# A change to a kernel

A Trainium2 kernel in raw Bass. Each change is traced through the code before it is run; then its result is given, and at the end why.

## The inputs

The reference program's inputs, by name, type and shape:

~~~text
x: float32 [6250, 256]
src: int32 [106250]
dst: int32 [106250]
edge_attr_16: float32 [106250, 16]
edge_attr_4: float32 [106250, 4]
edge_attr_64: float32 [106250, 64]
L0_gnn_W_up0: float32 [64, 64]
L0_gnn_W_up1: float32 [64, 64]
L0_gnn_M1: float32 [16, 64]
L0_gnn_M2: float32 [64, 64]
L0_gnn_M3: float32 [64, 64]
L0_gnn_M4: float32 [64, 256]
L0_gnn_W_lin0: float32 [64, 64]
L0_gnn_W_lin1: float32 [64, 64]
L0_gnn_Wsc0: float32 [64, 64]
L0_gnn_Wsc1: float32 [64, 64]
L0_gnn_Wc0: float32 [64, 5]
L0_gnn_Wc1: float32 [64, 4]
L0_gnn_WB0: float32 [64, 64]
L0_gnn_WB1: float32 [64, 64]
L0_gnn_gamma0: float32 [64]
L0_gnn_beta0: float32 [64]
L0_gnn_gamma1: float32 [64]
L1_gnn_W_src: float32 [256, 256]
L1_gnn_gamma: float32 [256]
L1_gnn_beta: float32 [256]
L2_gnn_W: float32 [256, 256]
L2_gnn_W_e: float32 [64, 256]
L2_gnn_att_src: float32 [8, 32]
L2_gnn_att_dst: float32 [8, 32]
L2_gnn_att_edge: float32 [8, 32]
L2_gnn_bias: float32 [256]
L2_gnn_gamma: float32 [256]
L2_gnn_beta: float32 [256]
L3_gnn_W: float32 [256, 256]
L3_gnn_att_src: float32 [8, 32]
L3_gnn_att_dst: float32 [8, 32]
L3_gnn_bias: float32 [256]
L3_gnn_gamma: float32 [256]
L3_gnn_beta: float32 [256]
~~~

## The kernel

This version passes the check below. Parts that the changes do not touch are left out, as marked.

~~~python
from contextlib import ExitStack
import numpy as np
import concourse.bass as bass
from concourse import mybir
F32 = mybir.dt.float32
BF16 = mybir.dt.bfloat16
I32 = mybir.dt.int32
ALU = mybir.AluOpType
ACT = mybir.ActivationFunctionType
AX = mybir.AxisListType
DVE = mybir.EngineType.DVE
PE = mybir.EngineType.PE
ds = bass.ds
P = 128
# ... lines 15 to 21 left out
ST = ET + NT
Z = 7
SP_ = Z * P
C = 64
H, CH = 8, 32
HW = CH + 1
TW = H * HW
# ... lines 29 to 34 left out
U = 16
NB = ST // U
U2 = 8
NB2 = ST // U2
UC = 8
# ... lines 40 to 46 left out
        self.sem, self.base, self.n = sem, 0, 0
    def inc(self, ins, by=1):
# ... lines 49 to 105 left out
def later(i):
    return not isinstance(i, int) or i > 0
def reach(eng, sem, value):
    if not isinstance(value, int) or value > 0:
        eng.wait_ge(sem, value)
# ... lines 111 to 116 left out
class Projection:
    names = ["w", "fold", "st", "ag", "ep", "sq", "rc", "h", "tr", "ht", "mm", "o", "st0", "st1", "kp", "sum", "sc"]
    def __init__(self, nc, k, tag, s, es, outputs, width, split=False, att=None, self_score=False):
        self.nc, self.k, self.outputs, self.split, self.att, self.self_score = nc, k, outputs, split, att, self_score
        self.S = {n: s[tag + n] for n in self.names}
        def sb(name, shape):
            return es.enter_context(nc.sbuf_tensor(tag + name, shape, F32))
# ... lines 124 to 138 left out
        self.psT = es.enter_context(nc.psum_tensor(tag + "psT", [P, 2, 512], F32))
# ... lines 140 to 148 left out
        nc, S, b = self.nc, self.S, t % 2
# ... lines 150 to 162 left out
        nc, S, k, at = self.nc, self.S, self.k, slice(t * G, (t + 1) * G)
# ... lines 164 to 169 left out
        nc, S, k = self.nc, self.S, self.k
# ... lines 171 to 188 left out
    def copy(self, eng, n, scalar=False):
        eng.wait_ge(self.S["tr"], n + 1)
        reach(eng, self.S["mm"], n - 1)
        to, of = self.hT[:, n % 2, :, :].rearrange("p q c -> p (q c)"), self.psT[:, n % 2, 0:2 * P]
# ... lines 193 to 209 left out
        nc, S, t = self.nc, self.S, n // G
# ... lines 211 to 232 left out
        nc, S, w = self.nc, self.S, self.w
# ... lines 234 to 266 left out
def prepare(nc, k, load_weights):
# ... lines 268 to 272 left out
    with es:
        S = {n: s["prep_" + n] for n in names + soft}
        def sb(name, shape, dt=F32):
            return es.enter_context(nc.sbuf_tensor("prep_" + name, shape, dt))
# ... lines 277 to 295 left out
        tf = sb("tf", [P, Z])
# ... lines 297 to 304 left out
        use = sb("use", [P, Z])
# ... lines 306 to 316 left out
        by = sb("by", [NB, 5, U])
# ... lines 318 to 446 left out
        def _(pe):
            def turned():
# ... lines 449 to 464 left out
                nc.tensor.transpose(ps[2][:, 64:64 + NB], usew[:, :], k.ident[0:NB, 0:NB]).then_inc(S["tr"], 1)
# ... lines 466 to 481 left out
        def _(v):
# ... lines 483 to 555 left out
            nc.vector.tensor_copy(metaT[:, :], ps[1][0:4 * Z, 3 * P:4 * P]).then_inc(S["me"], 1)
# ... lines 557 to 587 left out
            nc.vector.tensor_copy(metaT2[:, :], ps[0][0:2 * Z, 0:P]).then_inc(S["me"], 1)
            project(SECOND, THIRD)
            K = U + 1
# ... lines 591 to 638 left out
def project(nc, k, tag, load_weights, weight_loads, outputs, width, split=False, att=None, self_score=False):
    names = ["w", "h", "tr", "ht", "mm", "o", "sum", "fold", "st0", "st1", "kp", "sc"]
    es, s = scope(nc, [tag + n for n in names])
    with es:
        S = {n: s[tag + n] for n in names}
        def sb(name, shape, dt=F32):
            return es.enter_context(nc.sbuf_tensor(tag + name, shape, dt))
# ... lines 646 to 656 left out
        psT = es.enter_context(nc.psum_tensor(tag + "psT", [P, 2, 512], F32))
# ... lines 658 to 710 left out
        def _(pe):
# ... lines 712 to 714 left out
            def turn(t, b):
# ... lines 716 to 719 left out
                ins.then_inc(S["tr"], 1)
            def multiply(t, b):
# ... lines 722 to 730 left out
                ins.then_inc(S["mm"], 1)
# ... lines 732 to 737 left out
        def _(v):
# ... lines 739 to 756 left out
            def copy(t, b):
                v.wait_ge(S["tr"], t + 1)
                reach(v, S["mm"], t - 1)
                nc.vector.tensor_copy(hT[:, b, :, :].rearrange("p q c -> p (q c)"),
                                      psT[:, b, 0:2 * P]).then_inc(S["ht"], 1)
# ... lines 762 to 769 left out
            if att:
                c = Count(S["sc"])
                def step(ins):
                    c.inc(ins)
                    v.wait_ge(c.sem, c.value())
# ... lines 775 to 785 left out
def aggregate(nc, k, tag, w_e, att_edge):
# ... lines 787 to 789 left out
    with es:
        S = {n: s[tag + n] for n in names + ["gat0", "gat1", "gat2", "gat3"]}
        def sb(name, shape, dt=F32):
            return es.enter_context(nc.sbuf_tensor(tag + name, shape, dt))
        def pt(name, shape):
            return es.enter_context(nc.psum_tensor(tag + name, shape, F32))
        W = D + 1
        RING = 6
        NF = (ET + EU - 1) // EU
        idx = [sb(f"idx{b}", [P, U2], I32) for b in range(4)]
        rows = [sb(f"rows{b}", [P, U2, W]) for b in range(4)]
        sel = [sb(f"sel{b}", [P, U2, P]) for b in range(4)]
# ... lines 802 to 808 left out
        psA = pt("psA", [P, RING, 512])
# ... lines 810 to 846 left out
        def _(g):
            def gather(t, c, i, left):
                b, n = c % 4, turns(c, i)
                g.wait_ge(i_sem[b], n * 16 + 16)
                if later(n):
                    g.wait_ge(S["mm"], (t - 3) * U2)
                g.sem_inc(S["go"], 1)
# ... lines 854 to 859 left out
        def _(pe):
            def turn(t, b, n):
                pe.wait_ge(f_sem[b], n * 16 + (32 if isinstance(t, int) and t == NF - 1 else 16))
# ... lines 863 to 871 left out
            def multiply(t, c, i, left):
# ... lines 873 to 875 left out
                pe.wait_ge(S["sel"], t + 1)
                pe.wait_ge(r_sem[b], n * per + per)
                for u in range(U2):
                    reach(pe, S["acc"], t * U2 + (u + 1 - RING))
                    nc.tensor.matmul(psA[:, (c * U2 + u) % RING, 0:W], sel[b][:, u, :], rows[b][:, u, :], start=True,
                                     stop=True).then_inc(S["mm"], 1)
# ... lines 882 to 887 left out
        def _(a):
            def leave(t, b, n):
                a.wait_ge(S["ft"], t + 1)
                reach(a, S["em"], t - 3)
                nc.scalar.activation(fT[:, b, :], psF[:, :], ACT.Copy).then_inc(S["fe"], 1)
# ... lines 893 to 901 left out
            def one_hot(t, b):
# ... lines 903 to 908 left out
                nc.scalar.activation(sel[b][:, :, :], sel[b][:, :, :], ACT.Relu, bias=k.ones[:, 0:1], scale=-1.0
                                     ).then_inc(S["sel"], 1)
# ... lines 911 to 923 left out
        def _(v):
            for b in range(4):
                nc.vector.memset(rows[b][:, :, D:], 1.0).then_inc(S["cl"], 1)
            nc.vector.memset(k.acc[:, :, :], 0.0).then_inc(S["cl"], 1)
# ... lines 928 to 937 left out
            def add(t, c, i, left):
                _, at = nc.values_load_multi_w_load_instructions(
                    k.node_tile[0:1, ds(t * U2, U2)], engines=[DVE], min_val=0, max_val=NT - 1,
                    skip_runtime_bounds_check_because="made in prepare() from counts of at most NT - 1")
                for u in range(U2):
                    v.wait_ge(S["mm"], t * U2 + (u + 1))
                    if u == 0 and isinstance(t, int) and t == 0:
                        v.wait_ge(S["cl"], 5)
                    else:
                        v.wait_ge(S["acc"], t * U2 + u)
                    to = wide(k.acc[:, ds(at[u], 1), :])
                    nc.vector.tensor_tensor(to, to, psA[:, (c * U2 + u) % RING, 0:W], ALU.add).then_inc(S["acc"], 1)
            eras(v, add)
            v.wait_ge(S["acc"], ST)
            nc.vector.tensor_copy(k.deg[:, :], k.acc[:, :, D]).then_inc(S["deg"], 1)
            v.wait_ge(S["deg"], 1)
def convolve(nc, k, tag):
# ... lines 955 to 960 left out
    with es:
        S = {n: s[tag + n] for n in names + gats}
        def sb(name, shape, dt=F32):
            return es.enter_context(nc.sbuf_tensor(tag + name, shape, dt))
        def pt(name, shape):
            return es.enter_context(nc.psum_tensor(tag + name, shape, F32))
# ... lines 967 to 969 left out
        rows = [sb(f"rows{b}", [P, 2, 4, D]) for b in range(2)]
        sel = [sb(f"sel{b}", [P, UC, P]) for b in range(2)]
# ... lines 972 to 983 left out
        psT = pt("psT", [P, 2, 2, 2, D])
        psA = pt("psA", [P, 2, 2, D])
# ... lines 986 to 1026 left out
        def _(g):
            for w in (m1, m2, m3):
                g.memset(w[:], 0.0).then_inc(S["wf"], 1)
            def gather(t, b, i):
                g.wait_ge(i_sem[b], i * 16 + 16)
                for m in range(2):
                    if later(i):
                        g.wait_ge(S["x"], t * 2 + (m - 3))
                    g.sem_inc(S["go"], 1)
# ... lines 1036 to 1041 left out
        def _(a):
            def stage(q, t, b):
# ... lines 1044 to 1049 left out
                to = (rT, r1, r2, r3)[q][b]
                nc.scalar.activation(to[:, :], psM[:, b, 0:P] if q == 0 else psM[:, b, :],
                                     ACT.Copy if q == 0 else ACT.Silu).then_inc(S[("rx", "a1", "a2", "a3")[q]], 1)
            def spread(t, b, i, m):
                if m == 0:
                    a.wait_ge(ls_sem[b], i * 16 + 16)
                a.wait_ge(g_sem[b][m], i * 64 + 64)
                reach(a, S["msg"], t * 2 + (m - 1))
                for n in range(4):
                    row = rows[b][:, m, place(n), :].rearrange("p (k c) -> p k c", c=C)
                    for x in range(3):
                        ins = nc.scalar.activation(z[:, m, place(n), 1 + x:5 + x:3, :], row[:, 0:2 + x:1 + x, :],
                                                   ACT.Copy, scale=sh[b][:, 4 * m + n, 1 + x:2 + x])
                ins.then_inc(S["z"], 1)
            def scale(t, b, i, m):
                if m == 0:
                    a.wait_ge(S["sel"], t + 1)
# ... lines 1067 to 1100 left out
        def _(pe):
# ... lines 1102 to 1108 left out
            def layer(q, t, b):
                before, out = (("rx", "m1"), ("a1", "m2"), ("a2", "m3"))[q - 1]
                pe.wait_ge(S[before], t + 1)
# ... lines 1112 to 1119 left out
            def last_layer(t, b, m):
# ... lines 1121 to 1123 left out
                for q in range(2):
                    for u in range(2):
                        half = slice(u * C, u * C + C)
# ... lines 1127 to 1129 left out
            def multiply(t, b, m):
                pe.wait_ge(S["msg"], t * 2 + (m + 1))
                pe.wait_ge(S["sk"], t * 2 + (m + 1))
                for q in range(2):
# ... lines 1134 to 1143 left out
                    ins.then_inc(S["mm"], 1)
# ... lines 1145 to 1172 left out
        def _(v):
            nc.vector.memset(k.acc[:, :, 0:D], 0.0).then_inc(S["cl"], 1)
# ... lines 1175 to 1177 left out
            def select(t, b, i):
                reach(v, S["sk"], (t - 1) * 2)
                reach(v, S["mm"], (t - 1) * 4)
                nc.vector.tensor_tensor(sel[b][:, :, :], k.iota[:, :].unsqueeze(1).broadcast_to([P, UC, P]),
                                        k.dst_in[:, ds(t * UC, UC)].unsqueeze(2).broadcast_to([P, UC, P]),
                                        ALU.is_equal).then_inc(S["sel"], 1)
            def products(t, b, i, m):
# ... lines 1185 to 1201 left out
                nc.vector.tensor_tensor(pr[:, 1, :, 0, :], tp[:, :, 3, :], zs[:, :, 0, :], ALU.mult).then_inc(S["msg"], 1)
            def tiles_of(at, n):
                return nc.values_load_multi_w_load_instructions(
                    k.node_tile[0:1, ds(at, n)], engines=[DVE], min_val=0, max_val=NT - 1,
                    skip_runtime_bounds_check_because="made in prepare() from counts of at most NT - 1")[1]
            def add(t, m, at):
                for q in range(2):
                    v.wait_ge(S["mm"], t * 4 + (2 * m + q + 1))
                    for u in range(2):
                        if isinstance(t, int) and t + m + q + u == 0:
                            v.wait_ge(S["cl"], 1)
                        else:
                            v.wait_ge(S["acc"], t * UC + (4 * m + 2 * q + u))
                        to = wide(k.acc[:, ds(at[2 * q + u], 1), 0:D])
                        nc.vector.tensor_tensor(to, to, psA[:, q, u, :], ALU.add).then_inc(S["acc"], 1)
            select(0, 0, 0)
            def body(t, b, i):
                first = isinstance(t, int) and t == 0
# ... lines 1220 to 1229 left out
            v.wait_ge(S["acc"], ST)
def contract(nc, k, tag):
    names = ["w", "skip0", "skip1", "tr", "at", "lin", "a", "sq", "c", "b", "out", "o"]
    es, s = scope(nc, [tag + n for n in names])
    with es:
        S = {n: s[tag + n] for n in names}
        def sb(name, shape):
            return es.enter_context(nc.sbuf_tensor(tag + name, shape, F32))
        def pt(name, shape):
            return es.enter_context(nc.psum_tensor(tag + name, shape, F32))
# ... lines 1240 to 1246 left out
        A = sb("A", [P, 2, 4, 512])
# ... lines 1248 to 1252 left out
        psT = pt("psT", [P, 2, 512])
# ... lines 1254 to 1280 left out
        def _(pe):
            pe.wait_ge(S["w"], 16 * 12)
            def turn(g, h):
# ... lines 1284 to 1288 left out
                ins.then_inc(S["tr"], 1)
# ... lines 1290 to 1319 left out
        def _(a):
            def leave(g, h):
                a.wait_ge(S["tr"], 2 * g + h + 1)
# ... lines 1323 to 1327 left out
            def mapped(g):
                a.wait_ge(S["lin"], 2 * g + len(halves(g)))
                reach(a, S["b"], g - 1)
                rows, cols = shape(g)
# ... lines 1332 to 1342 left out
        def _(v):
            v.wait_ge(S["w"], 16 * 12)
            chain = Count(S["c"])
            def step(ins):
                chain.inc(ins)
                v.wait_ge(chain.sem, chain.value())
            def stt(out, in0, scalar, in1, op0, op1):
                return nc.vector.scalar_tensor_tensor(out=out, in0=in0, scalar=scalar, in1=in1, op0=op0, op1=op1)
            def polynomials(g):
                rows, cols = shape(g)
                b = g % 2
                a0, w, p0, p1 = A[rows, b, 0, cols], vv[rows, cols], q0[rows, cols], q1[rows, cols]
                def of(c, n):
# ... lines 1356 to 1372 left out
                stt(B[rows, b, 0, cols], w, of(c0, 2), p0, ALU.mult, ALU.add).then_inc(S["b"], 1)
# ... lines 1374 to 1392 left out
def batch_norm(nc, k, tag, gammas, betas, vectors):
# ... lines 1394 to 1397 left out
    with es:
        S = {n: s[tag + n] for n in names}
        if not vectors:
            S |= {f"g{b}": s[f"{tag}g{b}"] for b in range(2)}
        def sb(name, shape):
            return es.enter_context(nc.sbuf_tensor(tag + name, shape, F32))
# ... lines 1404 to 1463 left out
        def _(pe):
            def total(t, b, i, more):
                if not vectors:
                    pe.wait_ge(S["y"], t + 1)
                first = t == 0
                for g in range(G):
                    n = LN if t * G + g == NT - 1 else P
                    ins = nc.tensor.matmul(ps[:, 0, 0:D], k.ones[0:n, :], row(t * G + g)[0:n, :], start=first and g == 0,
                                           stop=not more and g == G - 1)
# ... lines 1473 to 1475 left out
            def total2(t, b, i, more):
                pe.wait_ge(S["sq"], t + 1)
                first = t == 0
                for g in range(G):
                    n = LN if t * G + g == NT - 1 else P
                    ins = nc.tensor.matmul(ps[:, 1, 0:D], k.ones[0:n, :], sq[0:n, b, g, :], start=first and g == 0,
                                           stop=not more and g == G - 1)
# ... lines 1483 to 1486 left out
        def _(v):
# ... lines 1488 to 1510 left out
            def center(t, b, i):
                out = k.acc[:, t * G:(t + 1) * G, 0:wd]
# ... lines 1513 to 1516 left out
            if vectors:
# ... lines 1518 to 1521 left out
                nc.vector.tensor_scalar(scale[:, C:D].rearrange("p (x c) -> p x c", x=3),
                                        std[:, 0:C].unsqueeze(1).broadcast_to([P, 3, C]),
# ... lines 1524 to 1547 left out
                    nc.vector.scalar_tensor_tensor(out=x, in0=tt[:, b], scalar=0.0, in1=x, op0=ALU.max,
                                                   op1=ALU.add).then_inc(S["x"], 1)
            for t in range(NG + 1):
                if t < NG:
                    apply(t, t % 2, t // 2)
                if t >= 1:
                    residual(t - 1, (t - 1) % 2, (t - 1) // 2)
# ... lines 1555 to 1568 stand in the diff
            return es.enter_context(nc.psum_tensor(tag + name, shape, F32))
        idx = [sb(f"idx{b}", [P, U], I32) for b in range(3)]
        rows = [sb(f"rows{b}", [P, U, RW]) for b in range(3)]
        bc = sb("bc", [P, U * P], BF16)
        ln = [sb(f"ln{b}", [HU, LW], BF16) for b in range(3)]
        LU = LW if own else LW - P
        hd = [sb(f"hd{b}", [1, HD]) for b in range(3)]
        ae = [sb(f"ae{b}", [HU, P]) for b in range(3)] if edge else None
        oneT = sb("oneT", [P, U * P], BF16)
        sel = sb("sel", [P, U, P])
        z = sb("z", [P, H, U])
        zz = sb("zz", [HU, P])
        sc = sb("sc", [HU, P])
        fwd = sb("fwd", [HU, P])
        loc = sb("loc", [HU, P])
        m1 = sb("m1", [HU, P])
        mx = sb("mx", [HU, P])
        df = sb("df", [HU, P])
        tf = sb("tf", [1, H, K])
        tb = sb("tb", [1, H, K])
        of = sb("of", [1, H, K])
        ob = sb("ob", [1, H, K])
        inc = sb("inc", [1, 2, HU])
        cin = sb("cin", [HU, 2])
        arg = sb("arg", [1, H])
        al = sb("al", [1, H])
        minus = sb("minus", [1, H])
        if own:
# ... lines 1597 to 1609 stand in the diff
                if later(i):
                    sp.wait_ge(gas[b], i * full)
                sp.dma_start(idx[b][:, :], k.src_of[:, ds(t * U, U)]).then_inc(ix[b], 16)
                reach(sp, S["oh"], t)
                sp.dma_start(bc[:, :], k.dst_rows[ds(t * U, U)].rearrange("t e -> (t e)").partition_broadcast(P)
                             ).then_inc(S["bc"], 16)
                if later(i):
                    sp.wait_ge(S["d"], t - 2)
                sp.dma_start(ln[b][:, 0:LU], k.lines[ds(t * U, U), 0:LU].unsqueeze(0).broadcast_to([H, U, LU])
                             ).then_inc(lns[b], 16)
                if edge:
# ... lines 1621 to 1627 stand in the diff
        def _(g):
# ... lines 1629 to 1636 stand in the diff
                                         ).then_inc(gas[b], 16)
            triples(g, NB, gather)
        @block.tensor
        def _(pe):
            def spread(t, b, i):
                _, at = nc.values_load_multi_w_load_instructions(
                    k.node_of[0:1, ds(t * K, U)], engines=[PE], min_val=0, max_val=NT - 1,
                    skip_runtime_bounds_check_because="made in prepare() from counts of at most NT - 1")
                pe.wait_ge(S["oh"], t + 1)
                reach(pe, S["z"], t)
# ... lines 1647 to 1676 stand in the diff
                pe.wait_ge(S["al"], t + 1)
# ... lines 1678 to 1717 stand in the diff
                ins.then_inc(S["c"], 1)
                a.wait_ge(S["c"], t * 2 + (half + 1))
                part = sel[:, u0:u0 + U // 2, :]
                nc.scalar.activation(part, part, ACT.Relu, bias=k.ones[:, 0:1], scale=-1.0).then_inc(S["sel"], 1)
            def body(t, b, i):
                if not (isinstance(t, int) and t == 0):
# ... lines 1724 to 1731 stand in the diff
                nc.scalar.activation(inc[0:1, 0, :].rearrange("o (h u) -> o h u", h=H), of[0:1, :, 0:U], ACT.Copy)
# ... lines 1733 to 1751 stand in the diff
        @block.vector
        def _(v):
            for t_, c_ in ((tb, LOW), (of, LOW), (minus, -1.0), (tf, LOW), (ob, LOW)):
                nc.vector.memset(t_[:, :] if t_ is minus else t_[:, :, :], c_).then_inc(S["init"], 1)
            nc.vector.memset(k.acc[:, :, :], 0.0).then_inc(S["init"], 1)
# ... lines 1757 to 1768 stand in the diff
                nc.vector.tensor_tensor(z[:, :, :], a_src, part[:, 0], ALU.add).then_inc(S["v"], 1)
                v.wait_ge(S["v"], t * 9 + 1)
                nc.vector.tensor_tensor(z[:, :, :], z[:, :, :], part[:, 1], ALU.add).then_inc(S["v"], 1)
                v.wait_ge(S["v"], t * 9 + 2)
                nc.vector.tensor_tensor(z[:, :, :], z[:, :, :], part[:, 2], ALU.add).then_inc(S["z"], 1)
            def within(t, b, i):
                v.wait_ge(S["zt"], t + 1)
                v.wait_ge(lns[b], i * 16 + 16)
                reach(v, S["tb"], t)
# ... lines 1778 to 1787 stand in the diff
                v.wait_ge(S["v"], t * 9 + 4)
                nc.vector.tensor_tensor_scan(fwd[:, :], ln[b][:, pen], sc[:, :], LOW, ALU.add, ALU.max
                                             ).then_inc(S["v"], 1)
                v.wait_ge(S["v"], t * 9 + 5)
                nc.vector.tensor_tensor_scan(loc[:, ::-1], ln[b][:, nextp][:, ::-1], fwd[:, ::-1], LOW, ALU.add, ALU.max
                                             ).then_inc(S["loc"], 1)
            def between(t, b, i):
                nc.vector.tensor_copy(tf[0:1, :, 0], of[0:1, :, U]).then_inc(S["v"], 1)
                v.wait_ge(hds[b], i * 16 + 16)
                v.wait_ge(S["tr"], t + 1)
                v.wait_ge(S["v"], t * 9 + 6)
                reach(v, S["cp"], t)
                def line(t_):
                    return t_[0:1, :, :].rearrange("o h u -> o (h u)")
                nc.vector.tensor_tensor_scan(line(ob)[:, ::-1], hd[b][0:1, H * K:2 * H * K][:, ::-1], line(tb)[:, ::-1],
                                             LOW, ALU.add, ALU.max).then_inc(S["v"], 1)
                nc.vector.tensor_tensor_scan(line(of), hd[b][0:1, 0:H * K], line(tf), LOW, ALU.add, ALU.max
                                             ).then_inc(S["lev"], 1)
                v.wait_ge(S["v"], t * 9 + 7)
                reach(v, S["al"], t)
                nc.vector.tensor_tensor(arg[0:1, :], tf[0:1, :, 0], ob[0:1, :, 0], ALU.subtract).then_inc(S["v"], 1)
                v.wait_ge(S["v"], t * 9 + 8)
                nc.vector.tensor_scalar(arg[0:1, :], arg[0:1, :], 0.0, hd[b][0:1, HD - 1:HD], ALU.min, ALU.mult
                                        ).then_inc(S["arg"], 1)
# ... lines 1812 to 1818 stand in the diff
                nc.vector.scalar_tensor_tensor(out=mx[:, :], in0=ln[b][:, suf], scalar=cin[:, 1:2], in1=m1[:, :],
                                               op0=ALU.add, op1=ALU.max).then_inc(S["mx"], 1)
                v.wait_ge(S["mx"], t + 1)
                if own:
                    nc.vector.tensor_tensor(me[:, :], ln[b][:, last], mx[:, :], ALU.mult)
# ... lines 1824 to 1850 stand in the diff
                    k.node_of[0:1, ds(t * K, K)], engines=[DVE], min_val=0, max_val=NT - 1,
                    skip_runtime_bounds_check_because="made in prepare() from counts of at most NT - 1")[1]
            def body(t, b, i):
                first = isinstance(t, int) and t == 0
                if first:
                    transpose_hot(0, 0, 0)
# ... lines 1857 to 1882 stand in the diff
    es, s = scope(nc, [tag + n for n in names])
    with es:
        S = {n: s[tag + n] for n in names}
        def sb(name, shape):
            return es.enter_context(nc.sbuf_tensor(tag + name, shape, F32))
        AWD = TW + (H if own else 0)
        NK = (G + 1) // 2
# ... lines 1890 to 1908 left out
        psY = es.enter_context(nc.psum_tensor(tag + "psY", [P, 2, NK, 2, D], F32))
        block = es.enter_context(nc.Block())
        sums = k.acc[:, :, 0:TW].rearrange("p n (h c) -> p n h c", c=HW)
        def group(t):
            return slice(t * G, (t + 1) * G)
        def spread(per_node, t):
            return per_node[:, group(t), :].unsqueeze(3).broadcast_to([P, G, H, CH])
        def by_head(t):
            return t.rearrange("p g (h c) -> p g h c", c=CH)
        def each(row):
            return row[:, :].unsqueeze(1).broadcast_to([P, G, D])
        @block.sync
        def _(sp):
            for n in range(2):
                sp.dma_start(bias_row[0:1, n, :], bias.unsqueeze(0)).then_inc(S["row"], 16)
# ... lines 1924 to 1939 left out
        def _(pe):
            pe.wait_ge(S["row"], 64)
            for t in range(NG):
# ... lines 1943 to 1945 left out
                for n in range(NK):
                    two = slice(2 * n, min(2 * n + 2, G))
                    w = two.stop - two.start
                    to = psY[:, t % 2, n, 0:w, :].rearrange("p g d -> p (g d)")
                    nc.tensor.matmul(to, k.ident[:, :], wide(m[:, t % 2, two, :]), start=True, stop=False)
                    nc.tensor.matmul(to, k.ident[:, :], wide(h[:, t % 2, two, :]), start=False, stop=False)
                    nc.tensor.matmul(to, k.ones[0:1, :], wide(bias_row[0:1, 0:w, :]), start=False, stop=True
                                     ).then_inc(S["y"], 1)
        @block.scalar
        def _(a):
            if own:
                a.wait_ge(S["d"], 5)
                nc.scalar.activation(ex[:, :, :, :], ex[:, :, :, :], ACT.Exp).then_inc(S["ex"], 1)
# ... lines 1959 to 1979 left out
        def _(v):
            if own:
                den = sums[:, :, :, CH]
                c = Count(S["d"])
                def step(ins):
                    c.inc(ins)
                    v.wait_ge(c.sem, c.value())
                step(nc.vector.tensor_scalar(alone[:, :], k.deg[:, :], 0.5, LOW, ALU.is_lt, ALU.mult))
                step(nc.vector.tensor_tensor(last[:, :, :], k.acc[:, :, TW:AWD], alone[:, :].unsqueeze(2).broadcast_to(
# ... lines 1989 to 1996 left out
                step(nc.vector.tensor_tensor(ex[:, :], ex[:, :], rden[:, :, :].unsqueeze(1).broadcast_to([P, 2, NT, H]),
                                             ALU.mult))
                factor = ex[:, 0]
            else:
                nc.vector.tensor_scalar(rden[:, :, :], sums[:, :, :, CH], 1e-16, None, ALU.add).then_inc(S["d"], 1)
# ... lines 2002 to 2004 left out
                factor = rden
            v.wait_ge(S["row"], 64)
            def mean(t):
                reach(v, S["y"], (t - 1) * NK)
                if own:
                    v.wait_ge(S[f"ld{t % 2}"], 16 * (t // 2 + 1))
                    nc.vector.tensor_tensor(by_head(h[:, t % 2]), mine[:, t % 2].rearrange(
                        "p g (h c) -> p g h c", c=HW)[:, :, :, 0:CH], spread(ex[:, 1], t), ALU.mult).then_inc(S["h"], 1)
                nc.vector.tensor_tensor(by_head(m[:, t % 2]), sums[:, group(t), :, 0:CH], spread(factor, t), ALU.mult
# ... lines 2014 to 2053 left out
def build(nc, ins, out):
# ... lines 2055 to 2074 left out
    with ExitStack() as es:
        def sb(name, shape, dt=F32):
            return es.enter_context(nc.sbuf_tensor(name, shape, dt))
# ... lines 2078 to 2085 left out
        k.ident = sb("ident", [P, P])
        k.ones = sb("ones", [P, P])
# ... lines 2088 to 2094 left out
        def weights0(sp, w, sem):
            for q in range(2):
                for o, n in ((0, 0 if q == 0 else 1), (1, 1)):
                    for m, name in enumerate(("W_up", "Wsc")):
                        sp.dma_start(w[o * C:(o + 1) * C, q, m * 128 + o * C:m * 128 + (o + 1) * C],
                                     w0[f"{name}{n}"]).then_inc(sem, 16)
# ... lines 2101 to 2107 left out
        def plain(sp, w, sem):
            for q in range(2):
                sp.dma_start(w[:, q, 0:D], ins["L1_gnn_W_src"][q * P:(q + 1) * P, :]).then_inc(sem, 16)
        def by_heads(name):
            def load(sp, w, sem):
                for q in range(2):
                    sp.dma_start(w[:, q, 0:TW].rearrange("p (h c) -> p h c", c=HW)[:, :, 0:CH],
                                 ins[name][q * P:(q + 1) * P, :].rearrange("p (h c) -> p h c", c=CH)).then_inc(sem, 16)
# ... lines 2116 to 2141 left out
~~~

## The check

Each version is built for the chip and then run in the instruction-level simulator with its race detector on. The run must end, and the outputs must be finite and agree with the reference within bounds. A version can fail by a data race, a semaphore race, a deadlock, NaN or inf, wrong values, a read of memory that it has not written, or a refusal by the build. The simulator fills memory that was never written with NaN and refuses most reads of bytes that still belong to an earlier tile.

## Change 1, to the kernel above

~~~diff
--- before.py
+++ after.py
@@ -1555,14 +1555,16 @@
             v.wait_ge(S["x"], NG)
 def gat(nc, k, tag, edge, own):
     names = ["ix0", "ix1", "ix2", "ln0", "ln1", "ln2", "hd0", "hd1", "hd2", "ae0", "ae1", "ae2", "bc",
-             "init", "oh", "sp", "z", "zt", "loc", "tb", "tr", "lev", "arg", "cc", "cp", "cs", "al", "A", "rs", "d", "dt", "w",
-             "msg", "sel", "mm", "acc", "c", "v", "mx", "go"]
+             "init", "oh", "z", "zt", "loc", "tb", "tr", "lev", "arg", "cc", "cp", "cs", "al", "rs", "d", "dt", "w",
+             "msg", "sel", "acc", "c", "v", "mx", "go"]
     es, s = scope(nc, [tag + n for n in names], [(tag + f"ga{b}", k.gathered.pop()) for b in range(3)])
     with es:
         S = {n: s[tag + n] for n in names + ["ga0", "ga1", "ga2"]}
         RW = TW + (H if own else 0)
         K = U + 1
         HU = H * U
+        Q = U // 4
+        HALF = RW // 2
         def sb(name, shape, dt=F32):
             return es.enter_context(nc.sbuf_tensor(tag + name, shape, dt))
         def pt(name, shape):
@@ -1597,13 +1599,18 @@
             me = sb("me", [HU, P])
         psE = pt("psE", [P, 512])
         psT = pt("psT", [HU, 512])
-        psC = pt("psC", [P, 512])
-        psA = pt("psA", [P, 4, 512])
+        psA = pt("psA", [P, 2, 3, 512])
         block = es.enter_context(nc.Block())
         ix, lns, hds, aes, gas = ([S[n + str(b)] for b in range(3)] for n in ("ix", "ln", "hd", "ae", "ga"))
+        quarter = [(S["zt"], 2), (S["tb"], 2), (S["cc"], 2), (S["dt"], 3)]
+        turned, others, ends_, starts = slice(0, P), slice(P, 2 * P), slice(2 * P, 3 * P), slice(0, P)
+        factor, brought = slice(3 * P, 3 * P + H), slice(3 * P + H, 3 * P + H + 2)
         full = 16 * U
         pen, pref, suf = slice(0, P), slice(P + 1, 2 * P + 1), slice(2 * P + 1, 3 * P + 1)
         nextp, last = slice(1, P + 1), slice(3 * P + 1, LW)
+        def summed(eng, t, q):
+            sem, more = quarter[q]
+            reach(eng, sem, t + more)
         @block.sync
         def _(sp):
             def load(t, b, i):
@@ -1621,7 +1628,7 @@
                     sp.dma_start(ae[b][:, :], k.edge_steps[ds(t * U, U), :].rearrange("u (h e) -> h u e", h=H)
                                  ).then_inc(aes[b], 16)
                 if later(i):
-                    sp.wait_ge(S["A"], t - 2)
+                    sp.wait_ge(S["dt"], t - 1)
                 sp.dma_start(hd[b][:, :], k.heads[ds(t, 1), :]).then_inc(hds[b], 16)
             triples(sp, NB, load)
         @block.gpsimd
@@ -1629,8 +1636,8 @@
             def gather(t, b, i):
                 g.wait_ge(ix[b], i * 16 + 16)
                 for u in range(U):
-                    if later(i) and u % 4 == 0:
-                        g.wait_ge(S["mm"], t * U + (u + 4 - 3 * U))
+                    if later(i) and u % Q == 0:
+                        summed(g, t - 3, u // Q)
                         g.sem_inc(S["go"], 1)
                     g.indirect_dma_start(rows[b][:, u, 0:TW], None, k.sender_rows,
                                          bass.IndirectOffsetOnAxis(ap=idx[b][:, u:u + 1], axis=0)
@@ -1647,30 +1654,37 @@
                 for u in range(U):
                     ins = nc.tensor.matmul(psE[:, u * 3 * H:(u + 1) * 3 * H], oneT[:, u * P:(u + 1) * P],
                                            wide(k.recv[:, ds(at[u], 1), :]), start=True, stop=True)
-                ins.then_inc(S["sp"], 1)
-            def sums(t, b, steps):
-                for u in steps:
-                    if u % (U // 2) == 0:
-                        half = u // (U // 2)
-                        pe.wait_ge(S["msg"], t * 2 + (half + 1))
-                        pe.wait_ge(S["sel"], t * 2 + (half + 1))
-                    reach(pe, S["acc"], t * U + (u - 3))
-                    nc.tensor.matmul(psA[:, u % 4, 0:RW], sel[:, u, :], rows[b][:, u, :], start=True,
-                                     stop=True).then_inc(S["mm"], 1)
+                return ins
+            def sums(t, b, q):
+                half = q // 2
+                if q % 2 == 0:
+                    pe.wait_ge(S["msg"], t * 2 + (half + 1))
+                    pe.wait_ge(S["sel"], t * 2 + (half + 1))
+                reach(pe, S["acc"], t * U + Q * (q - 1))
+                to = psA[:, q % 2]
+                for n in range(Q):
+                    u = q * Q + n
+                    if n == 3:
+                        ins = nc.tensor.matmul(to[:, 2, 0:RW], sel[:, u, :], rows[b][:, u, :], start=True, stop=True)
+                        continue
+                    for o in range(2):
+                        ins = nc.tensor.matmul(to[:, o, n * HALF:(n + 1) * HALF], sel[:, u, :],
+                                               rows[b][:, u, o * HALF:(o + 1) * HALF], start=True, stop=True)
+                return ins
             def turn(t):
                 pe.wait_ge(S["z"], t + 1)
                 reach(pe, S["msg"], t * 2)
-                nc.tensor.transpose(psT[:, 0:P], z[:, :, :].rearrange("p h u -> p (h u)"), k.ident[:, :]
+                reach(pe, S["rs"], t)
+                nc.tensor.transpose(psT[:, turned], z[:, :, :].rearrange("p h u -> p (h u)"), k.ident[:, :]
                                     ).then_inc(S["zt"], 1)
             def edges_of(t):
                 pe.wait_ge(S["loc"], t + 1)
-                reach(pe, S["rs"], t)
-                nc.tensor.transpose(psC[0:1, 0:HU], loc[:, P - 1:P], k.ident[:, :])
-                nc.tensor.transpose(psC[0:1, HU:2 * HU], loc[:, 0:1], k.ident[:, :]).then_inc(S["tb"], 1)
+                nc.tensor.transpose(psT[0:1, ends_], loc[:, P - 1:P], k.ident[:, :])
+                nc.tensor.transpose(psT[0:1, starts], loc[:, 0:1], k.ident[:, :]).then_inc(S["tb"], 1)
             def columns(t, b, i):
                 pe.wait_ge(S["cp"], t + 1)
                 for a in range(2):
-                    ins = nc.tensor.matmul(psC[0:HU, 2 * HU + a:2 * HU + a + 1], inc[0:1, a, :], k.ones[0:1, 0:1],
+                    ins = nc.tensor.matmul(psT[0:HU, brought][:, a:a + 1], inc[0:1, a, :], k.ones[0:1, 0:1],
                                            start=True, stop=True)
                 ins.then_inc(S["cc"], 1)
             def factors(t, b, i):
@@ -1678,40 +1692,42 @@
                 pe.wait_ge(S["cs"], t + 1)
                 pe.wait_ge(hds[b], i * 16 + 16)
                 at = hd[b][0:1, 2 * H * K:2 * H * K + P]
-                nc.tensor.matmul(psC[:, 3 * P:3 * P + H], at, al[0:1, :], start=True, stop=False)
-                nc.tensor.matmul(psC[:, 3 * P:3 * P + H], at, minus[0:1, :], start=False, stop=True).then_inc(S["A"], 1)
+                nc.tensor.matmul(psT[:, factor], at, al[0:1, :], start=True, stop=False)
+                nc.tensor.matmul(psT[:, factor], at, minus[0:1, :], start=False, stop=True)
             def back(t):
                 pe.wait_ge(S["d"], t + 1)
                 if own:
-                    nc.tensor.transpose(psT[:, 2 * P:3 * P], me[:, :], k.ident[:, :])
-                nc.tensor.transpose(psT[:, P:2 * P], df[:, :], k.ident[:, :]).then_inc(S["dt"], 1)
+                    nc.tensor.transpose(psT[:, others], me[:, :], k.ident[:, :])
+                nc.tensor.transpose(psT[:, turned], df[:, :], k.ident[:, :]).then_inc(S["dt"], 1)
             def body(t, b, i):
                 before = (b - 1) % 3
                 first = isinstance(t, int) and t == 0
-                spread(t, b, i)
                 if not first:
-                    sums(t - 1, before, range(0, 3))
+                    sums(t - 1, before, 0)
                 turn(t)
                 if not first:
-                    sums(t - 1, before, range(3, 7))
+                    sums(t - 1, before, 1)
                 edges_of(t)
                 if not first:
-                    sums(t - 1, before, range(7, 11))
+                    sums(t - 1, before, 2)
                 columns(t, b, i)
                 if not first:
-                    sums(t - 1, before, range(11, 15))
+                    sums(t - 1, before, 3)
+                if not (isinstance(t, int) and t == NB - 1):
+                    spread(t + 1, (b + 1) % 3, i + (b + 1) // 3)
+                factors(t, b, i)
                 back(t)
-                factors(t, b, i)
-                if not first:
-                    sums(t - 1, before, range(15, 16))
             pe.wait_ge(S["init"], 6)
+            spread(0, 0, 0).then_inc(S["dt"], 1)
             triples(pe, NB, body)
-            sums(NB - 1, (NB - 1) % 3, range(U))
+            for q in range(4):
+                sums(NB - 1, (NB - 1) % 3, q).then_inc(quarter[q][0], 1)
         @block.scalar
         def _(a):
             def one_hot(t, half):
                 u0 = half * (U // 2)
-                reach(a, S["mm"], t * U + (u0 + U // 2 - U))
+                if not (isinstance(t, int) and t == 0):
+                    summed(a, t - 1, half * 2 + 1)
                 for u in range(u0, u0 + U // 2):
                     ins = nc.scalar.activation(sel[:, u, :], k.iota[:, :], ACT.Abs, bias=k.dst_in[:, ds(t * U + u, 1)],
                                                scale=-1.0)
@@ -1724,8 +1740,8 @@
                     one_hot(t - 1, 1)
                 a.wait_ge(S["tb"], t + 1)
                 reach(a, S["lev"], t)
-                nc.scalar.activation(tf[0:1, :, 1:K], psC[0:1, 0:HU].rearrange("o (h u) -> o h u", h=H), ACT.Copy)
-                nc.scalar.activation(tb[0:1, :, 0:U], psC[0:1, HU:2 * HU].rearrange("o (h u) -> o h u", h=H), ACT.Copy
+                nc.scalar.activation(tf[0:1, :, 1:K], psT[0:1, ends_].rearrange("o (h u) -> o h u", h=H), ACT.Copy)
+                nc.scalar.activation(tb[0:1, :, 0:U], psT[0:1, starts].rearrange("o (h u) -> o h u", h=H), ACT.Copy
                                      ).then_inc(S["tr"], 1)
                 a.wait_ge(S["lev"], t + 1)
                 reach(a, S["cc"], t)
@@ -1733,19 +1749,18 @@
                 nc.scalar.activation(inc[0:1, 1, :].rearrange("o (h u) -> o h u", h=H), ob[0:1, :, 1:K], ACT.Copy
                                      ).then_inc(S["cp"], 1)
                 a.wait_ge(S["arg"], t + 1)
-                reach(a, S["A"], t)
+                reach(a, S["dt"], t + 1)
                 nc.scalar.activation(al[:, :], arg[:, :], ACT.Exp).then_inc(S["al"], 1)
                 a.wait_ge(S["cc"], t + 1)
                 reach(a, S["d"], t)
-                nc.scalar.activation(cin[:, :], psC[0:HU, 2 * HU:2 * HU + 2], ACT.Copy).then_inc(S["cs"], 1)
-                a.wait_ge(S["dt"], t + 1)
+                nc.scalar.activation(cin[:, :], psT[0:HU, brought], ACT.Copy).then_inc(S["cs"], 1)
+                a.wait_ge(S["dt"], t + 2)
                 by = rows[b][:, :, 0:TW].rearrange("p u (h c) -> p h u c", c=HW)[:, :, :, CH]
                 if own:
                     nc.scalar.activation(rows[b][:, :, TW:RW].rearrange("p u h -> p h u"),
-                                         psT[:, 2 * P:3 * P].rearrange("p (h u) -> p h u", h=H), ACT.Copy)
-                nc.scalar.activation(psT[:, 3 * P:4 * P], psT[:, P:2 * P], ACT.Exp)
-                nc.scalar.activation(by, psT[:, P:2 * P].rearrange("p (h u) -> p h u", h=H), ACT.Exp
-                                     ).then_inc(S["w"], 1)
+                                         psT[:, others].rearrange("p (h u) -> p h u", h=H), ACT.Copy)
+                nc.scalar.activation(by, psT[:, turned].rearrange("p (h u) -> p h u", h=H), ACT.Exp)
+                nc.scalar.activation(psT[:, turned], psT[:, turned], ACT.Exp).then_inc(S["w"], 1)
                 one_hot(t, 0)
             triples(a, NB, body)
             one_hot(NB - 1, 1)
@@ -1757,12 +1772,12 @@
             v.wait_ge(S["init"], 6)
             def transpose_hot(t, b, i):
                 v.wait_ge(S["bc"], t * 16 + 16)
-                reach(v, S["sp"], t)
+                reach(v, S["dt"], t)
                 nc.vector.tensor_scalar(oneT[:, :], bc[:, :], k.lane[:, 0:1], None, ALU.is_equal
                                         ).then_inc(S["oh"], 1)
             def score(t, b, i):
                 v.wait_ge(gas[b], i * full + full)
-                v.wait_ge(S["sp"], t + 1)
+                v.wait_ge(S["dt"], t + 1)
                 reach(v, S["zt"], t)
                 a_src = rows[b][:, :, 0:TW].rearrange("p u (h c) -> p h u c", c=HW)[:, :, :, CH]
                 part = psE[:, 0:U * 3 * H].rearrange("p (u q h) -> p q h u", q=3, h=H)
@@ -1778,10 +1793,10 @@
                 useless = k.mask[:, ds(t, 1)]
                 if edge:
                     v.wait_ge(aes[b], i * 16 + 16)
-                    nc.vector.scalar_tensor_tensor(out=zz[:, :], in0=psT[:, 0:P], scalar=useless, in1=ae[b][:, :],
+                    nc.vector.scalar_tensor_tensor(out=zz[:, :], in0=psT[:, turned], scalar=useless, in1=ae[b][:, :],
                                                    op0=ALU.add, op1=ALU.add).then_inc(S["v"], 1)
                 else:
-                    nc.vector.tensor_scalar(zz[:, :], psT[:, 0:P], useless, None, ALU.add).then_inc(S["v"], 1)
+                    nc.vector.tensor_scalar(zz[:, :], psT[:, turned], useless, None, ALU.add).then_inc(S["v"], 1)
                 v.wait_ge(S["v"], t * 9 + 3)
                 nc.vector.scalar_tensor_tensor(out=sc[:, :], in0=zz[:, :], scalar=0.2, in1=zz[:, :], op0=ALU.mult,
                                                op1=ALU.max).then_inc(S["v"], 1)
@@ -1812,7 +1827,7 @@
                 v.wait_ge(S["lev"], t + 1)
             def differ(t, b, i):
                 v.wait_ge(S["cs"], t + 1)
-                reach(v, S["dt"], t)
+                reach(v, S["dt"], t + 1)
                 nc.vector.scalar_tensor_tensor(out=m1[:, :], in0=ln[b][:, pref], scalar=cin[:, 0:1], in1=loc[:, :],
                                                op0=ALU.add, op1=ALU.max).then_inc(S["v"], 1)
                 v.wait_ge(S["v"], t * 9 + 9)
@@ -1824,27 +1839,33 @@
                 nc.vector.tensor_tensor(df[:, :], sc[:, :], mx[:, :], ALU.subtract).then_inc(S["d"], 1)
             def weigh(t, b, i):
                 v.wait_ge(S["w"], t + 1)
-                weight = psT[:, 3 * P:4 * P].rearrange("p (h u) -> p u h", h=H)
+                weight = psT[:, turned].rearrange("p (h u) -> p u h", h=H)
                 for half in range(2):
                     u = slice(half * (U // 2), (half + 1) * (U // 2))
                     r = rows[b][:, u, 0:TW].rearrange("p u (h c) -> p u h c", c=HW)
                     nc.vector.tensor_tensor(r[:, :, :, 0:CH], r[:, :, :, 0:CH],
                                             weight[:, u, :].unsqueeze(3).broadcast_to([P, U // 2, H, CH]), ALU.mult
                                             ).then_inc(S["msg"], 1)
-            def add(t, at, steps):
-                for u in steps:
-                    v.wait_ge(S["mm"], t * U + (u + 1))
+            def add(t, at, q):
+                summed(v, t, q)
+                of = psA[:, q % 2]
+                for n in range(Q):
+                    u = q * Q + n
                     if u:
                         v.wait_ge(S["acc"], t * U + u)
                     else:
                         v.wait_ge(S["rs"], t + 1)
                     to = wide(k.acc[:, ds(at[u], 1), :])
-                    nc.vector.tensor_tensor(to, to, psA[:, u % 4, 0:RW], ALU.add).then_inc(S["acc"], 1)
+                    if n == 3:
+                        nc.vector.tensor_tensor(to, to, of[:, 2, 0:RW], ALU.add).then_inc(S["acc"], 1)
+                    else:
+                        to = to.rearrange("p (o d) -> p o d", o=2)
+                        nc.vector.tensor_tensor(to, to, of[:, 0:2, n * HALF:(n + 1) * HALF], ALU.add).then_inc(S["acc"], 1)
             def rescale(t, at):
-                v.wait_ge(S["A"], t + 1)
+                v.wait_ge(S["w"], t + 1)
                 v.wait_ge(S["acc"], t * U)
                 to = wide(k.acc[:, ds(at[U], 1), 0:TW]).rearrange("p (h c) -> p h c", c=HW)
-                nc.vector.scalar_tensor_tensor(out=to, in0=psC[:, 3 * P:3 * P + H].unsqueeze(2).broadcast_to([P, H, HW]),
+                nc.vector.scalar_tensor_tensor(out=to, in0=psT[:, factor].unsqueeze(2).broadcast_to([P, H, HW]),
                                                scalar=1.0, in1=to, op0=ALU.add, op1=ALU.mult).then_inc(S["rs"], 1)
             def tiles_of(t):
                 return nc.values_load_multi_w_load_instructions(
@@ -1857,26 +1878,26 @@
                 else:
                     at = tiles_of(t - 1)
                 score(t, b, i)
-                if not first:
-                    add(t - 1, at, range(0, 3))
+                if not (isinstance(t, int) and t == NB - 1):
+                    transpose_hot(t + 1, (b + 1) % 3, i + (b + 1) // 3)
                 within(t, b, i)
                 if not first:
-                    add(t - 1, at, range(3, 7))
+                    add(t - 1, at, 0)
                 between(t, b, i)
                 if not first:
-                    add(t - 1, at, range(7, 11))
+                    add(t - 1, at, 1)
                 differ(t, b, i)
-                if not first:
-                    add(t - 1, at, range(11, U))
-                if not (isinstance(t, int) and t == NB - 1):
-                    transpose_hot(t + 1, (b + 1) % 3, i + (b + 1) // 3)
                 if first:
                     v.sem_inc(S["rs"], 1)
                 else:
+                    add(t - 1, at, 2)
+                    add(t - 1, at, 3)
                     rescale(t, at)
                 weigh(t, b, i)
             triples(v, NB, body)
-            add(NB - 1, tiles_of(NB - 1), range(U))
+            at = tiles_of(NB - 1)
+            for q in range(4):
+                add(NB - 1, at, q)
             v.wait_ge(S["acc"], ST)
 def attend(nc, k, tag, bias, gamma, beta, own, out=None):
     names = ["row", "ld0", "ld1", "h", "d", "ex", "t", "y", "sa", "ag", "ep", "sq", "sh", "n", "u", "x", "s0", "s1", "ag2", "gm"]
~~~

### Trace

1. Hunks in order.
- Names: `sp`, `A` and `mm` go; `Q = 4` and `HALF = RW // 2` (132, or 136 with `own`) arrive.
- PSUM: `psC` goes; `psA` becomes `[P, 2, 3, 512]`; `psT` takes over `psC`'s contents through the slices `ends_`, `starts`, `factor`, `brought`.
- `quarter` and `summed` replace `mm` by `zt`, `tb`, `cc`, `dt`.
- SP: the `hd` reload waits on `dt`. Pool: `gather` waits on `summed`.
- PE: `spread(t + 1)` runs ahead, sums go by quarters, `factors` precedes `back`.
- ACT: new columns; the exps are swapped and one is now in place.
- DVE: `transpose_hot(t + 1)` moves up, adds go by quarters, `rescale` waits on `w`.

2. Space and shapes. `psE` is 1 bank, `psT` 1 and `psA` 2*3 = 6: eight banks, exactly 16 KiB per partition. The printed part of this scope allocates no other PSUM. In `psT` the highest column is 3*128+8+2 = 394, below 512. In `psA` three pieces of 136 end at 408, so each matmul stays in one bank; the fourth uses `to[:, 2, 0:RW]`, at most 272. RW is 264 or 272, so `"p (o d) -> p o d", o=2` gives `[P, 2, HALF]`, matching `of[:, 0:2, ...]`. That DVE operand steps 512 elements inside a partition, across two banks, with dim 0 still the partitions; only one input is PSUM, so it is legal.

3. Do the borrowed semaphores mean what `summed` claims? MATMULs complete in program order, as the Trainium skill's TensorE page states, so a later increment covers earlier matmuls. `sums(t-1, 0)` precedes `turn(t)`, whose increment makes `zt` = t+1 = (t-1)+2. Quarter 1 precedes `edges_of(t)`: `tb` = t+1. Quarter 2 precedes `columns(t)`: `cc` = t+1. Quarter 3 precedes `back(t)`. `dt` starts at 1 from `spread(0, 0, 0).then_inc(S["dt"], 1)`, so `back(t)` makes it t+2 = (t-1)+3. The tail increments each quarter's semaphore once: `zt`, `tb`, `cc` reach NB+1 and `dt` NB+2, exactly what `add(NB - 1, at, q)` asks. All these increments come from PE, so no other source can satisfy such a wait.

4. `psA` reuse. `reach(pe, S["acc"], t * U + Q * (q - 1))`: for tile 0 the values are -4 (skipped), 0 (skipped), 4 and 8; for tile 5 they are 76, 80, 84, 88. Quarter 0 of tile 5 overwrites slot 0, last used by quarter 2 of tile 4, whose adds end at 64+12 = 76. Quarter 3 overwrites slot 1, whose quarter 1 ends at 88. While DVE reads one slot, PE writes the other three banks.

5. Every `psT` access shares one bank, so is each adjacent pair ordered? `turn(t)` waits `msg` 2t and `rs` t: `weigh(t-1)` and `rescale(t-1)` have read, and both waited on `w`, so ACT is past its exps too. `within(t)` reads `turned` after `zt` t+1; `edges_of` overwrites those columns as `starts` only after `loc` t+1. ACT reads after `tb`; `columns` waits `cp`, which follows `lev`, which follows `tr`. ACT copies `brought` after `cc`; meanwhile PE touches only `psA` and `psE`, and `factors` waits `cs` t+1. `back` then waits `d`, and ACT waits `dt` t+2. DVE returns after `w` t+1. This chain leaves no overlapping pair of engines.

6. Does `factor` survive until `rescale`? `back` writes columns 0:256 and `factor` is 384:392. Clearing written-bits leaves data alone, and the accumulating pair is adjacent on PE. `w` t+1 implies `dt` t+2, hence `factors(t)` complete. At t = 0 `rescale` is replaced by `sem_inc`, and `add` of tile 0 still finds `rs` 1.

7. The in-place exp: ACT first reads `turned` into `by`, then reads and overwrites `turned`. Could the second write harm the first read? Both walk the same columns of one bank, and the second instruction must itself read them before it writes, so likely not. The danger the skill measures is a read after a write with no wait; this is a write after a read. Had the old order been kept, `by` would have received exp of exp; it was swapped. `.then_inc(S["w"], 1)` sits on the second, so `weigh` and `rescale` follow both.

8. `psE` and `oneT`. `spread(t+1)` waits `oh` t+2 and `z` t+1, so `score(t)` has read `psE`. `spread(t)` sits before `back(t-1)`, therefore `dt` t+1 covers it; `score(t)` waits exactly that, as does `transpose_hot(t+1)` through `reach(v, S["dt"], t)` at its own t. For t = 0 both values are 1, met by the prologue. The last trip skips t+1 = NB on both engines.

9. Remaining buffers.
- `rows`: `gather(t)` needs quarters of t-3; for t = 3 the waits are `zt` 2, `tb` 2, `cc` 2, `dt` 3, all after those sums.
- `hd`: `dt` t-1 is `back(t-3)`, after `factors(t-3)`; DVE's read led to `arg`, earlier.
- `al`: `dt` t+1 covers `factors(t-1)`.
- `df` and `me`: `dt` t+1 covers `back(t-1)`.
- `loc`: `tb` t covers `edges_of(t-1)`.
- `sel`: the first half waits for quarter 1, the second for quarter 3; `one_hot(t-1, 1)` needs `dt` t+1, already seen by ACT's previous body.

10. Can the new order lock? In trip 1 DVE runs `score(1)` with `dt` 2, then `transpose_hot(2)`. That needs `bc` of load 2, which needs `oh` 2, given in body 0, and no completion from trip 1. PE does quarter 0 (`msg` 1, `sel` 1), `turn(1)`, then quarter 1. DVE's `within(1)` yields `loc`, then `add(0, at, 0)` raises `acc` to 4. PE does `edges_of(1)`; its quarter 2 needs `acc` 4, `msg` 2 and `sel` 2, the last from `one_hot(0, 1)`, which has no `summed` wait. DVE runs `between`, and `add` of quarter 1 makes `acc` 8. PE does `columns`, quarter 3 (`acc` 8), and `spread(2)` with `oh` 3. `differ(1)` gives `d`, so `back` proceeds.

11. DVE then takes quarter 2 on `cc` 2 and quarter 3 on `dt` 3. `back(1)` needs only `al`, `cs` and `d`, all issued before these adds, so no circle closes. `rescale(1)` waits `w` 2 and `acc` 16. The tail alternates likewise: quarter 2 of NB-1 waits for the adds of quarter 0, whose `zt` NB+1 comes from the tail itself.

12. Names. No `S["sp"]`, `S["A"]` or `S["mm"]` remains in the printed `gat`. The local `of` in `add` hides the tensor only there, and `at` in `body` is bound on every non-first trip. The body of `triples` is left out; the `later` and `isinstance` guards match its use by the existing `transpose_hot`.

13. Weighing. No fault was followed to a failure. The riskiest access is the crowded `psT` bank, especially `turn` overwriting columns that DVE still needs; `reach(pe, S["msg"], t * 2)` with `reach(pe, S["rs"], t)` closes it. The in-place exp and the exactly full PSUM leave a small residue. The forecast is a pass.

Verdict before the run: it passes the check (chance of passing: 87 in 100).

### Result

The version passed the check. It also gave the right result on a Trainium2 chip.

## Why change 1 passed

A near version failed with a data race:

~~~text
PsumBankConflict: PSUM bank conflict (core 0): DVE READ(g2psT) and the earlier Activation WRITE(g2psT) both use PSUM bank 1, partitions 0-31, and nothing orders them: the earlier instruction is Activation instruction #5969 and engine DVE is only synchronized with Activation instructions through #5967.
Prior Instruction I-17679 : ACT Activation out=[dt.float32@g2psT_set:[[512, 128], [1, 128]]] in=[dt.float32@g2psT_set:[[512, 128], [1, 128]], 0, 1, 0] func=ActivationFunctionType.Exp  update:S[g2w]++1
[cut]
~~~

From that version to this one:

~~~diff
--- before.py
+++ after.py
@@ -1863,5 +1863,5 @@
                         nc.vector.tensor_tensor(to, to, of[:, 0:2, n * HALF:(n + 1) * HALF], ALU.add).then_inc(S["acc"], 1)
             def rescale(t, at):
-                v.wait_ge(S["dt"], t + 2)
+                v.wait_ge(S["w"], t + 1)
                 v.wait_ge(S["acc"], t * U)
                 to = wide(k.acc[:, ds(at[U], 1), 0:TW]).rearrange("p (h c) -> p h c", c=HW)
~~~

`psT` is a single PSUM bank that now holds the score transposes, the carried maxima and `factor`. The easiest place to break is `rescale`. It reads `psT[:, factor]`, columns 384 to 391, while ACT may still run `nc.scalar.activation(psT[:, turned], psT[:, turned], ACT.Exp)` on columns 0 to 127. The columns are disjoint, but the bank and partitions are shared.

The deciding rule is the Trainium skill's PSUM page: two engines must not access one bank and 32-partition quadrant at once, whatever the address. The message applies the same rule.

`v.wait_ge(S["w"], t + 1)` keeps it right, because the in-place exp, ACT's last `psT` access of the tile, carries `.then_inc(S["w"], 1)`.

The near version waited on `dt` at `t + 2` instead. That covers PE's write of `factor`, but the same PE increment also releases ACT's exps. Its message names the Exp in place on 128 columns of `g2psT`, updating `g2w`, as unordered with a DVE read of `g2psT`: DVE was synchronized only through #5967, and the Exp is #5969. The reading instruction is cut off, but it must be `rescale`: its wait is the only line that differs, and `weigh`, the next DVE reader of `psT`, still waits on `w` itself. The near version was not run on a chip.

The trace in hindsight. The forecast was right. Steps 5 and 7 decided it: "`weigh` and `rescale` follow both" states exactly the order that the near version lost, and step 6 adds that `w` also covers `factors(t)`. Step 13 ranked `turn` as the riskiest access; the near run shows `rescale`'s wait to be another critical one.

Step 11 is false in "`back(1)` needs only `al`, `cs` and `d`": `factors`, ahead of it on PE, also has `pe.wait_ge(hds[b], i * 16 + 16)`. This is harmless, since DVE's `between` has already waited for the same load.

Recounted and correct: the `acc` values 76, 80, 84, 88; `dt` from 1 to NB + 2; column end 394; eight banks. Step 12 rests on the left-out `triples`. The result settles the doubts about the in-place exp and full PSUM.

To carry over. When PSUM tensors are merged into one bank, check each reader's wait against the last access by every other engine to that bank, not only against the producer of the columns read.
